# A change to a kernel

A Trainium2 kernel in raw Bass for eight cores. Each change is traced through the code before it is run; then its result is given, and at the end why.

## The inputs

From the reference program:

~~~python
kernel_name = 'mk_decoder_preln_d2_seqx_r8_c76c82'
~~~

The reference program's inputs, by name, type and shape, before any split over the cores:

~~~text
x: float32 [4, 256, 256]
ctx_512: float32 [4, 1601, 64]
L0_attn_W_qkvz: float32 [256, 12288]
L0_attn_W_ba: float32 [256, 64]
L0_attn_conv_w: float32 [8192, 4]
L0_attn_dt_bias: float32 [32]
L0_attn_A_log: float32 [32]
L0_attn_norm_weight: float32 [128]
L0_attn_W_out: float32 [4096, 256]
L0_xattn_Wq: float32 [2048, 256]
L0_xattn_w_kc_q: float32 [16, 128, 192]
L0_xattn_w_kc_kv: float32 [16, 128, 64]
L0_xattn_W_qr: float32 [16, 192, 64]
L0_xattn_W_kr: float32 [16, 64, 64]
L0_xattn_Wo: float32 [256, 2048]
L0_ffn_w_gate: float32 [1024, 256]
L0_ffn_w_up: float32 [1024, 256]
L0_ffn_w_down: float32 [256, 1024]
L1_attn_Wq: float32 [256, 256]
L1_attn_Wk: float32 [64, 256]
L1_attn_Wv: float32 [64, 256]
L1_attn_Wp: float32 [256, 256]
L1_xattn_Wq: float32 [256, 256]
L1_xattn_Wkv_expand: float32 [512, 64]
L1_xattn_Wout: float32 [256, 256]
L1_ffn_gate_weight: float32 [64, 256]
L1_ffn_w_gate: float32 [64, 256, 96]
L1_ffn_w_up: float32 [64, 256, 96]
L1_ffn_w_down: float32 [64, 96, 256]
~~~

## The kernel

This version passes the check below. Parts that the changes do not touch are left out, as marked.

~~~python
from contextlib import ExitStack
import concourse.bass as bass
import concourse.mybir as mybir
F32, BF16 = mybir.dt.float32, mybir.dt.bfloat16
ALU = mybir.AluOpType
ACT = mybir.ActivationFunctionType
AX_X = mybir.AxisListType.X
P = 128
CORES = 8
B, SEQ, D = 4, 256, 256
KD = D // P
C = SEQ // P
# ... lines 13 to 16 left out
class Shared:
    def __init__(self, nc, ctx):
        self.nc, self.ctx = nc, ctx
        self.x = self.sb("x", [P, C, D])
        self.xnT = self.sb("xnT", [P, KD, SEQ])
        self.ident = self.sb("ident", [P, 4, P])
        self.neghalf = self.sb("neghalf", [P, 16])
        self.sems = []
        self.bank = ctx.enter_context(nc.psum_tensor("bank", [P, 8, BANK], F32))
    def sb(self, name, shape):
        return self.ctx.enter_context(self.nc.sbuf_tensor(name, shape, F32))
    def sem(self, name):
        self.sems.append(self.nc.alloc_semaphore(name=name))
        return self.sems[-1]
# ... lines 31 to 38 left out
        def _(sp):
            sp.dma_start(m.x[:], x.rearrange("(c p) d -> p c d", p=P)).then_inc(s_load, 16)
            fetch(sp)
            sp.wait_ge(s_load, 32)
        @block.scalar
        def _(act):
            act.dma_start(m.ident[:], ident4.rearrange("p (n q) -> p n q", n=4)).then_inc(s_load, 16)
        @block.vector
        def _(dve):
            nc.vector.memset(m.neghalf[:], -0.5)
def layer_norm(nc, m, tag, tiles, fetch=None):
# ... lines 50 to 52 left out
    with ExitStack() as tmp:
        def sb(name, shape):
            return tmp.enter_context(nc.sbuf_tensor(f"{tag}_{name}", shape, F32))
# ... lines 56 to 61 left out
                def _(sp):
                    fetch(sp)
            @block.vector
            def _(dve):
                for t in tiles:
                    nc.vector.bn_stats(stat[:, t, :], m.x[:, t, :]).then_inc(s_stat, 1)
                for j, t in enumerate(tiles):
                    dve.wait_ge(s_stat, j + 1)
                    nc.vector.bn_aggr(mv[:, t, :], stat[:, t, :]).then_inc(s_mv, 1)
                dve.wait_ge(s_mv, n)
                nc.vector.tensor_scalar(vare[:, t0:t0 + n], mv[:, t0:t0 + n, 1], 1e-5, None, ALU.add).then_inc(s_eps, 1)
                dve.wait_ge(s_rstd, 1)
                for t in tiles:
                    nc.vector.tensor_scalar(xn[:, t, :], m.x[:, t, :], mv[:, t, 0:1], rstd[:, t:t + 1],
                                            ALU.subtract, ALU.mult).then_inc(s_xn, 1)
            @block.gpsimd
            def _(pool):
                pool.wait_ge(s_eps, 1)
                nc.gpsimd.tensor_tensor(rstd[:, t0:t0 + n], vare[:, t0:t0 + n], m.neghalf[:, 0:n],
                                        ALU.pow).then_inc(s_rstd, 1)
            @block.tensor
            def _(pe):
                for j, t in enumerate(tiles):
                    pe.wait_ge(s_xn, j + 1)
                    for k in range(KD):
                        last = nc.tensor.transpose(m.bank[:, t, P * k:P * k + P], xn[:, t, P * k:P * k + P],
                                                   m.ident[:, 0, :])
                    last.then_inc(s_tr, 1)
            @block.scalar
            def _(act):
                for j, t in enumerate(tiles):
                    act.wait_ge(s_tr, j + 1)
                    nc.scalar.activation(m.xnT[:, :, P * t:P * t + P],
                                         m.bank[:, t, 0:KD * P].rearrange("p (k n) -> p k n", k=KD),
                                         ACT.Copy).then_inc(s_copied, 1)
                act.wait_ge(s_copied, n)
HK, GR, HW = 16, 2, P
HV = HK * GR
TAPS = 4
J = 4
# ... lines 102 to 105 left out
class DeltaGates:
    ROWS = ROUNDS * GR * C * J
    def __init__(self, nc, m, ctx, d, gates):
# ... lines 109 to 111 left out
        def sb(name, shape, dt=F32):
            return ctx.enter_context(nc.sbuf_tensor(f"dg_{name}", shape, dt))
# ... lines 114 to 123 left out
        self.turned = m.bank[0:self.ROWS, 0, 0:P]
# ... lines 125 to 146 left out
    def vector(self, dve):
        v, s = self.nc.vector, self.s
        t, ab, ex, u, den, e0, ln = self.t, self.ab, self.ex, self.u, self.den, self.e0, self.ln
# ... lines 150 to 212 left out
        self.sem, self.n = sem, len(names)
# ... lines 214 to 219 left out
def delta_attention(nc, m, norm, d):
    s_w, s_wz = m.sem("dn_w"), m.sem("dn_wz")
    with ExitStack() as tmp:
        def sb(name, shape):
            return tmp.enter_context(nc.sbuf_tensor(f"dn_{name}", shape, F32))
# ... lines 225 to 233 left out
def delta_rounds(nc, m, d, gates, first_gates, w, wz, s_w, s_wz):
# ... lines 235 to 266 left out
    V = ["ss"] + [("e", g) for g in range(4)] + [("kd", h) for h in range(GR)]
# ... lines 268 to 278 left out
    G = ["r", "nk", "rq", "r2", "c2"]
# ... lines 280 to 318 left out
    def first(e):
# ... lines 320 to 322 left out
    with ExitStack() as tmp:
        def sb(name, shape):
            return tmp.enter_context(nc.sbuf_tensor(f"dn_{name}", shape, F32))
        cw = [sb(f"cw{s}", [P, J, NCH, TAPS]) for s in range(2)]
        wo = sb("wo", [HW, J, GR, D])
        nw = sb("nw", [HW, 1])
        ones = sb("ones", [P, P])
        rows = tmp.enter_context(nc.sbuf_tensor("dn_rows", [3, 4 * J * P], BF16))
# ... lines 331 to 347 left out
        X = sb("X", [P, 4, 4, P])
# ... lines 349 to 353 left out
        S = sb("S", [HW, GR, J, HW])
# ... lines 355 to 357 left out
        qs = sb("qs", [P, GR, J, HW])
# ... lines 359 to 365 left out
            def _(sp):
                for dst, src in ((masks, "masks"), (nw, "nw")):
                    sp.dma_start(dst[:], d["dn_" + src]).then_inc(s_cst, 16)
                for e in range(ROUNDS):
                    s = e % 2
                    sp.wait_ge(vj.sem, vj.after(e - 2, LAST_CONV))
                    sp.dma_start(cw[s][:], d["dn_cw"][e]).then_inc(s_cw[s], 16)
                    if first(e):
                        sp.wait_ge(first_gates.s["r2"], 1)
                    else:
                        sp.wait_ge(pj.sem, pj.after(e - 1, ZJ[-1]))
                        sp.dma_start(wz[:], d["dn_wz"][e]).then_inc(s_wz, 16)
                    sp.wait_ge(pm.sem, pm.after(e - 1, ("a", 3)))
                    for n in range(3):
                        sp.dma_start(rows[n:n + 1, :], first_gates.parts[4 * J * e:4 * J * e + 4 * J, n, :]).then_inc(s_rows, 16)
                    if not last_round(e):
                        sp.wait_ge(pj.sem, pj.after(e, PJ[-1]))
                        sp.dma_start(w[:], d["dn_w"][e + 1]).then_inc(s_w, 16)
                    sp.wait_ge(pm.sem, pm.after(e - 1, ("out", 3)))
                    sp.dma_start(wo[:], d["dn_wo"][e]).then_inc(s_wo, 16)
# ... lines 386 to 635 left out
                            act.wait_ge(pm.sem, pm.after(e - 2, ("qs", GR - 1)))
# ... lines 637 to 721 left out
                        pool.wait_ge(vm.sem, vm.after(e, ("ms", c, h)))
# ... lines 723 to 831 left out
                        t.tensor_tensor(qs[:, h], bank(("qs", h)), cols(eg[:, 1::C, h]), ALU.mult).then_inc(vm.sem, 1)
# ... lines 833 to 842 left out
                        dve.wait_ge(vm.sem, vm.after(e, ("qs", h)))
# ... lines 844 to 853 left out
L, LR, CQ, KW = 64, 64, 192, P
# ... lines 855 to 860 left out
def latent_attention(nc, m, tag, d, fetch_later):
    LEN = d["mla_ctxT"].shape[1]
    LT = (LEN + P - 1) // P
    LAST = LEN - (LT - 1) * P
    UNITS = HEADS * C
    PER = 2 * C
# ... lines 867 to 877 left out
     s_sc, s_nh, s_nm, s_ex, s_tot, s_rc, s_pn, s_tr, s_pa, s_pd, s_pv, s_ctc, s_y, s_x) = (
# ... lines 879 to 882 left out
    with ExitStack() as tmp:
        def sb(name, shape, dt=F32):
            return tmp.enter_context(nc.sbuf_tensor(f"mla_{name}", shape, dt))
# ... lines 886 to 889 left out
        nh, nm = sb("nh", [P, 2, 2]), sb("nm", [P, 2])
        ss, tot, rec = sb("ss", [P, 2, 3]), sb("tot", [P, 2]), sb("rec", [P, 2])
        fold = tmp.enter_context(ExitStack())
        def early(name, shape):
            return fold.enter_context(nc.sbuf_tensor(f"mla_{name}", shape, F32))
# ... lines 895 to 911 left out
        def wo(i, h): return part(tall, KW + D + L, D, i, h)
# ... lines 913 to 926 left out
        with nc.Block() as block:
            @block.sync
            def _(sp):
                fetch_rest(sp)
            @block.tensor
            def _(pe):
                for i in range(PAIRS + 3):
# ... lines 934 to 961 left out
                    if 0 <= n < PAIRS:
# ... lines 963 to 965 left out
                        for k in range(KD):
                            for h in range(2):
                                at = 2 * L * k + L * h
# ... lines 969 to 990 left out
            def _(act):
                for i in range(PAIRS + 3):
# ... lines 993 to 1009 left out
                    if n >= 0:
                        act.wait_ge(s_q, n + 1)
                        nc.scalar.activation(q2[:, 2 * n:2 * n + 2, :],
                                             m.bank[:, 4 + n % 2, :].rearrange("p (h n) -> p h n", h=2),
                                             ACT.Copy).then_inc(s_qc, 1)
            @block.vector
            def _(dve):
                def outputs(i):
                    if i < PAIRS:
                        dve.wait_ge(s_c4, i + 1)
                        nc.vector.tensor_copy(wouts[:, i, :], m.bank[:, 3, 0:D]).then_inc(s_e4, 1)
                    n = i - 2
                    if 0 <= n < PAIRS:
                        dve.wait_ge(s_c3, n + 1)
                        if n >= 2:
                            dve.wait_ge(s_q, n - 1)
# ... lines 1026 to 1029 left out
                def rotate(n):
# ... lines 1031 to 1036 left out
                    elif n == 2:
                        dve.wait_ge(s_kc, 1)
                        dve.wait_ge(s_ks, 1)
                        t.tensor_tensor(rot[:], rot[:], sw, ALU.add).then_inc(s_kt, 1)
# ... lines 1041 to 1051 left out
        PT = sb("PT", [P, 2, LT, PER * P])
        cT = sb("cT", [P, PAIRS, SEQ])
        with nc.Block() as block:
            @block.tensor
            def _(pe):
# ... lines 1057 to 1059 left out
                def scores(u):
                    head, t = u // C, u % C
                    for half in range(2):
                        if u:
                            pe.wait_ge(s_ex, 3 * (u - 1) + (1 if half == 0 else 3))
                        for c in (2 * half, 2 * half + 1):
                            rows, (at, width) = slice(L * (c % 2), L * (c % 2) + L), CHUNKS[c]
                            nc.tensor.matmul(m.bank[:, c, 0:width], q2[rows, head, P * t:P * t + P],
                                             rot[rows, at:at + width], start=True, stop=True).then_inc(s_sc, 1)
                def transposes(v):
                    pe.wait_ge(s_pn, v + 1)
                    if v:
                        pe.wait_ge(s_pa, 2 * v)
                    nc.tensor.transpose(m.bank[0:LAST, 4, 0:P], prob[:, v % 2, P * (LT - 1):LEN],
                                        m.ident[:, 0, :]).then_inc(s_tr, 1)
                    for n, tiles in enumerate(FULL):
                        if n == 0 and v:
                            pe.wait_ge(s_pd, 2 * v)
                        if n == 2:
                            pe.wait_ge(s_pd, 2 * v + 1)
# ... lines 1080 to 1083 left out
                def context(p, tiles):
                    if tiles[0] == 0:
                        pe.wait_ge(s_pa, 2 * PER * (p + 1))
                        pe.wait_ge(s_pd, 2 * PER * (p + 1))
# ... lines 1088 to 1095 left out
                    if tiles[-1] == LT - 1:
                        last.then_inc(s_pv, 1)
                def outputs(pairs):
                    for i in pairs:
                        pe.wait_ge(s_ctc, i + 1)
                        for t in range(C):
                            last = nc.tensor.matmul(m.bank[:, t, 0:D], cT[:, i, P * t:P * t + P], wouts[:, i, :],
                                                    start=(i == 0), stop=(i == PAIRS - 1))
                            if i == PAIRS - 1:
                                last.then_inc(s_y, 1)
                for u in range(UNITS + 1):
# ... lines 1107 to 1110 left out
                    if u == UNITS:
                        pe.wait_ge(s_ex, 3 * UNITS)
# ... lines 1113 to 1120 left out
            def _(pool):
                for u in range(UNITS):
                    pool.wait_ge(s_rc, u + 1)
                    nc.gpsimd.tensor_scalar(prob[:, u % 2, :], prob[:, u % 2, :], rec[:, u % 2:u % 2 + 1], 1.0,
                                            ALU.mult, ALU.mult).then_inc(s_pn, 1)
            @block.scalar
            def _(act):
                def copy(v, n):
                    act.wait_ge(s_tr, 4 * v + n + 2)
                    nc.scalar.activation(PT[:, v // PER % 2, 4 * n:4 * n + 4, P * (v % PER):P * (v % PER) + P],
                                         m.bank[:, 4 + (n + 1) % 3, :].rearrange("p (a t) -> p a t", a=4),
                                         ACT.Copy).then_inc(s_pa, 1)
                for u in range(UNITS + 1):
                    if u < UNITS:
                        act.wait_ge(s_nm, u + 1)
                        if u >= 2:
                            act.wait_ge(s_tr, 4 * u - 4)
                        bias = nm[:, u % 2:u % 2 + 1]
                        nc.scalar.activation(prob[:, u % 2, 0:CUT].rearrange("p (b n) -> p b n", b=2), m.bank[:, 0:2, 0:Q4],
                                             ACT.Exp, bias=bias, accum_out=ss[:, u % 2, 0:1]).then_inc(s_ex, 1)
                        nc.scalar.activation(prob[:, u % 2, CUT:MID], m.bank[:, 2, 0:WIDE],
                                             ACT.Exp, bias=bias, accum_out=ss[:, u % 2, 1:2]).then_inc(s_ex, 1)
                        nc.scalar.activation(prob[:, u % 2, MID:LEN], m.bank[:, 3, 1:WIDE],
                                             ACT.Exp, bias=bias, accum_out=ss[:, u % 2, 2:3]).then_inc(s_ex, 1)
                    if u:
                        v = u - 1
                        if v >= 2 * PER:
                            act.wait_ge(s_pv, v // PER - 1)
                        copy(v, 1)
                        copy(v, 2)
                    if u > PER and u % PER == 0:
                        p = u // PER - 2
                        act.wait_ge(s_pv, p + 1)
                        nc.scalar.activation(cT[:, p, :], m.bank[:, 7, 0:SEQ], ACT.Copy).then_inc(s_ctc, 1)
                act.wait_ge(s_pv, PAIRS)
                nc.scalar.activation(cT[:, PAIRS - 1, :], m.bank[:, 7, 0:SEQ], ACT.Copy).then_inc(s_ctc, 1)
            @block.vector
            def _(dve):
                for u in range(UNITS + 1):
                    if u < UNITS:
                        if u >= 2:
                            dve.wait_ge(s_ex, 3 * u - 3)
                        for half, width in enumerate((Q4, WIDE)):
                            dve.wait_ge(s_sc, 4 * u + 2 * half + 2)
                            nc.vector.tensor_reduce(nh[:, u % 2, half:half + 1], m.bank[:, 2 * half:2 * half + 2, 0:width],
                                                    mybir.AxisListType.XY, ALU.max, negate=True).then_inc(s_nh, 1)
                        dve.wait_ge(s_nh, 2 * u + 2)
                        nc.vector.tensor_tensor(nm[:, u % 2:u % 2 + 1], nh[:, u % 2, 0:1], nh[:, u % 2, 1:2],
                                                ALU.min).then_inc(s_nm, 1)
                    if u:
                        v = u - 1
                        at = slice(P * (v % PER), P * (v % PER) + P)
                        if v >= 2 * PER:
                            dve.wait_ge(s_pv, v // PER - 1)
                        dve.wait_ge(s_tr, 4 * v + 1)
                        nc.vector.tensor_copy(PT[0:LAST, v // PER % 2, LT - 1, at], m.bank[0:LAST, 4, 0:P]).then_inc(s_pd, 1)
                        dve.wait_ge(s_tr, 4 * v + 2)
                        nc.vector.tensor_copy(PT[:, v // PER % 2, 0:4, at],
                                              m.bank[:, 5, :].rearrange("p (a t) -> p a t", a=4)).then_inc(s_pd, 1)
                    if u < UNITS:
                        dve.wait_ge(s_ex, 3 * u + 3)
                        if u >= 2:
                            dve.wait_ge(s_pn, u - 1)
                        nc.vector.tensor_reduce(tot[:, u % 2:u % 2 + 1], ss[:, u % 2, :], AX_X, ALU.add).then_inc(s_tot, 1)
                        dve.wait_ge(s_tot, u + 1)
                        nc.vector.reciprocal(rec[:, u % 2:u % 2 + 1], tot[:, u % 2:u % 2 + 1]).then_inc(s_rc, 1)
                for t in range(C):
                    dve.wait_ge(s_y, t + 1)
                    nc.vector.tensor_tensor(m.x[:, t, :], m.bank[:, t, 0:D], m.x[:, t, :], ALU.add).then_inc(s_x, 1)
HIDDEN = 1024
HB = HIDDEN // P
class MlpWeights:
    def __init__(self, nc, ctx, d):
# ... lines 1194 to 1196 left out
        self.loaded = nc.alloc_semaphore(name="ffn_loaded")
# ... lines 1198 to 1200 left out
def gated_mlp(nc, m, tag, w, fetch_later):
    s_gu, s_sg, s_h, s_y, s_x = (m.sem(f"ffn_{n}") for n in ("gu", "sg", "h", "y", "x"))
    STEPS = HB // 2
    layer_norm(nc, m, tag, range(C), fetch_later)
    with ExitStack() as tmp:
        sg = tmp.enter_context(nc.sbuf_tensor("ffn_silu", [P, 2, 2, SEQ], F32))
# ... lines 1207 to 1209 left out
        with nc.Block() as block:
            @block.tensor
            def _(pe):
# ... lines 1213 to 1221 left out
                def down(e):
# ... lines 1223 to 1228 left out
                    last.then_inc(s_y, 1)
# ... lines 1230 to 1234 left out
                        down(e - 1)
            @block.scalar
            def _(act):
                for e in range(STEPS):
                    act.wait_ge(s_gu, e + 1)
                    if e >= 2:
                        act.wait_ge(s_h, e - 1)
                    nc.scalar.activation(sg[:, e % 2], two(2 * (e % 2)), ACT.Silu).then_inc(s_sg, 1)
            @block.vector
            def _(dve):
                for e in range(STEPS):
                    dve.wait_ge(s_sg, e + 1)
                    if e >= 2:
                        dve.wait_ge(s_y, e - 1)
                    nc.vector.tensor_tensor(hT[:, e % 2], two(2 * (e % 2) + 1), sg[:, e % 2], ALU.mult).then_inc(s_h, 1)
                dve.wait_ge(s_y, STEPS)
                for t in range(C):
# ... lines 1252 to 1257 stand in the diff
        self.held = {n: ctx.enter_context(nc.sbuf_tensor(f"{tag}_{n}", list(src.shape), F32))
                     for n, src in self.names.items()}
        self.loaded = nc.alloc_semaphore(name=f"{tag}_loaded")
    def load(self, eng):
        for n, src in self.names.items():
            eng.dma_start(self.held[n][:], src).then_inc(self.loaded, 16)
class ContextKeys:
    def __init__(self, nc, ctx, weights):
# ... lines 1266 to 1273 stand in the diff
        for g in range(G):
            last = nc.tensor.matmul(m.bank[:, 4 + g // 2, SEQ * (g % 2):SEQ * (g % 2) + SEQ], W["wk"][:, g, 0, 0, :],
                                    W["ctxT"][:, 0, :], start=True, stop=True)
        for c in range(C):
            last = nc.tensor.matmul(m.bank[:, 7, D * c:D * c + D], W["ctxT"][:, 0, P * c:P * c + P], W["wv"][:, 0, :],
                                    start=True, stop=True)
        last.then_inc(self.projected, 1)
    def copy(self, nc, m, act):
        act.wait_ge(self.projected, 1)
# ... lines 1283 to 1289 stand in the diff
    SCALE = float(HD) ** -0.5
    W = weights.held
# ... lines 1292 to 1300 stand in the diff
        def sb(name, shape):
# ... lines 1302 to 1329 stand in the diff
                for v in range(VERSIONS):
                    for g in range(G):
                        for k in range(KD):
                            last = nc.tensor.matmul(queries(v)[:, g], wq[:, g, k, v, :], m.xnT[:, k, own],
                                                    start=(k == 0), stop=(k == KD - 1))
                last.then_inc(s_q, 1)
                if not context:
                    for half in range(2):
                        for v in range(VERSIONS):
                            for a in range(2):
                                for k in range(KD):
                                    last = nc.tensor.matmul(keys(v, half)[:, a], wk[:, 2 * half + a, k, v, :], m.xnT[:, k, :],
                                                            start=(k == 0), stop=(k == KD - 1))
                        last.then_inc(s_k, 1)
                    for c in range(C):
                        for k in range(KD):
                            last = nc.tensor.matmul(m.bank[:, 6 + c, 0:VH * HD], m.xnT[:, k, P * c:P * c + P], wv[:, k, :],
# ... lines 1347 to 1401 stand in the diff
                if context:
# ... lines 1403 to 1409 stand in the diff
                                                    m.bank[:, 6 + c, 0:VH * HD].rearrange("p (h n) -> p h n", h=VH), ACT.Copy)
                    last.then_inc(s_vc, 1)
                    keys_of.copy(nc, m, act)
# ... lines 1413 to 1433 stand in the diff
                if not context:
                    cs = (W["cos"], W["sin"])
                    dve.wait_ge(weights.loaded, 16 * len(weights.names))
                    dve.wait_ge(s_q, 1)
                    for v in range(2):
                        last = nc.vector.tensor_tensor(qprod[:, v], queries(v), cs[v][:, own].unsqueeze(1).to_broadcast([P, G, P]),
                                                       ALU.mult)
                    last.then_inc(s_qp, 1)
                    dve.wait_ge(s_qp, 1)
                    nc.vector.tensor_tensor(qT[:], qprod[:, 0], qprod[:, 1], ALU.add).then_inc(s_qs, 1)
                    for half in range(2):
                        pair = slice(2 * half, 2 * half + 2)
                        dve.wait_ge(s_k, half + 1)
                        for v in range(2):
                            last = nc.vector.tensor_tensor(kprod[:, v, pair, :], keys(v, half),
                                                           cs[v][:].unsqueeze(1).to_broadcast([P, 2, SEQ]), ALU.mult)
                        last.then_inc(s_kp, 1)
# ... lines 1451 to 1475 stand in the diff
EXPERTS, TOP, EW = 64, 8, 96
EG = 4
SLOTS_MOE = 11
STEPS = EXPERTS // EG
GW = EG * EW
HT = GW // P
UPS = KD * 2 * GW
STEP_COLS = UPS + HT * D
class ExpertWeights:
    def __init__(self, nc, ctx, d, slots):
        self.d, self.slots = d, slots
        self.ring = ctx.enter_context(nc.sbuf_tensor("moe_ring", [P, slots, STEP_COLS], F32))
        self.loaded = [nc.alloc_semaphore(name=f"moe_loaded{s}") for s in range(slots)]
        self.route = ctx.enter_context(nc.sbuf_tensor("moe_route", [P, KD, EXPERTS], F32))
        self.route_loaded = nc.alloc_semaphore(name="moe_route_loaded")
    def load(self, eng, e):
        eng.dma_start(self.ring[:, e % self.slots], self.d["m1_w"][e]).then_inc(self.loaded[e % self.slots], 16)
# ... lines 1493 to 1498 left out
    def side(self, e, side, k):
        at = (2 * k + side) * GW
        return self.ring[:, e % self.slots, at:at + GW]
    def down(self, e, c):
        at = UPS + c * D
        return self.ring[:, e % self.slots, at:at + D]
def route(nc, m, w, weight):
    s_lg, s_cp, s_mx, s_rep, s_sel, s_sub, s_exp, s_em, s_sum, s_rec, s_w = (
        m.sem(f"rt_{n}") for n in ("lg", "cp", "mx", "rep", "sel", "sub", "exp", "em", "sum", "rec", "w"))
    with ExitStack() as tmp:
        def sb(name, shape):
            return tmp.enter_context(nc.sbuf_tensor(f"rt_{name}", shape, F32))
        lg, rest, sel, ex, em = (sb(n, [P, EXPERTS]) for n in ("logits", "rest", "sel", "ex", "em"))
        top, tot, rec = sb("top", [P, TOP]), sb("tot", [P, 1]), sb("rec", [P, 1])
        with nc.Block() as block:
            @block.tensor
            def _(pe):
                pe.wait_ge(w.route_loaded, 16)
                for k in range(KD):
                    last = nc.tensor.matmul(m.bank[:, 0, 0:EXPERTS], m.xnT[:, k, P * OWN:P * OWN + P], w.route[:, k, :],
                                            start=(k == 0), stop=(k == KD - 1))
                last.then_inc(s_lg, 1)
            @block.vector
            def _(dve):
                dve.wait_ge(s_lg, 1)
                nc.vector.tensor_copy(lg[:], m.bank[:, 0, 0:EXPERTS]).then_inc(s_cp, 1)
                dve.wait_ge(s_cp, 1)
                nc.vector.max(top[:], lg[:]).then_inc(s_mx, 1)
                dve.wait_ge(s_mx, 1)
                nc.vector.match_replace(rest[:], top[:], lg[:], NEG).then_inc(s_rep, 1)
                nc.vector.tensor_tensor(ex[:], lg[:], top[:, 0:1].to_broadcast([P, EXPERTS]), ALU.subtract).then_inc(s_sub, 1)
                dve.wait_ge(s_rep, 1)
                nc.vector.tensor_tensor(sel[:], rest[:], lg[:], ALU.not_equal).then_inc(s_sel, 1)
                dve.wait_ge(s_exp, 1)
                dve.wait_ge(s_sel, 1)
                nc.vector.tensor_tensor(em[:], ex[:], sel[:], ALU.mult).then_inc(s_em, 1)
                dve.wait_ge(s_em, 1)
                nc.vector.tensor_reduce(tot[:], em[:], AX_X, ALU.add).then_inc(s_sum, 1)
                dve.wait_ge(s_sum, 1)
                nc.vector.reciprocal(rec[:], tot[:]).then_inc(s_rec, 1)
                dve.wait_ge(s_rec, 1)
                nc.vector.tensor_scalar(weight[:], em[:], rec[:], None, ALU.mult).then_inc(s_w, 1)
                dve.wait_ge(s_w, 1)
            @block.scalar
            def _(act):
                act.wait_ge(s_sub, 1)
                nc.scalar.activation(ex[:], ex[:], ACT.Exp).then_inc(s_exp, 1)
def experts(nc, m, norm, w, out, s_out):
    s_gu, s_sg, s_wg, s_h, s_ht, s_htc, s_y, s_x = (
        m.sem(f"moe_{n}") for n in ("gu", "sg", "wg", "h", "ht", "htc", "y", "x"))
    layer_norm(nc, m, norm, [OWN])
    with ExitStack() as tmp:
        def sb(name, shape):
            return tmp.enter_context(nc.sbuf_tensor(f"moe_{name}", shape, F32))
# ... lines 1553 to 1558 left out
        with nc.Block() as block:
            @block.sync
            def _(sp):
                for e in range(w.slots, STEPS):
                    sp.wait_ge(s_y, e - w.slots + 1)
                    w.load(sp, e)
                sp.wait_ge(s_x, 1)
                sp.dma_start(out, m.x[:, OWN, :]).then_inc(s_out, 16)
                sp.wait_ge(s_out, 16)
            @block.tensor
            def _(pe):
# ... lines 1570 to 1586 left out
                def down(e):
# ... lines 1588 to 1591 left out
                    last.then_inc(s_y, 1)
# ... lines 1593 to 1600 left out
            def _(act):
                for e in range(STEPS + 1):
                    if e < STEPS:
                        act.wait_ge(s_gu, e + 1)
                        if e >= 2:
                            act.wait_ge(s_wg, e - 1)
                        nc.scalar.activation(sg[:, e % 2], side(e, 0).rearrange("p (a n) -> p a n", a=EG),
                                             ACT.Silu).then_inc(s_sg, 1)
                    if e:
                        v = e - 1
                        act.wait_ge(s_ht, v + 1)
                        if v >= 2:
                            act.wait_ge(s_y, v - 1)
                        nc.scalar.activation(hT[:, v % 2], m.bank[:, 4 + v % 2, 0:GW].rearrange("p (c t) -> p c t", c=HT),
                                             ACT.Copy).then_inc(s_htc, 1)
            @block.gpsimd
            def _(pool):
                for e in range(STEPS):
                    pool.wait_ge(s_sg, e + 1)
                    if e >= 2:
                        pool.wait_ge(s_h, e - 1)
                    nc.gpsimd.tensor_tensor(wg[:, e % 2], sg[:, e % 2],
                                            weight[:, EG * e:EG * e + EG].unsqueeze(2).to_broadcast([P, EG, EW]),
                                            ALU.mult).then_inc(s_wg, 1)
            @block.vector
            def _(dve):
                for e in range(STEPS):
                    dve.wait_ge(s_wg, e + 1)
                    if e >= 2:
                        dve.wait_ge(s_ht, e - 1)
                    nc.vector.tensor_tensor(h[:, e % 2], side(e, 1), wg[:, e % 2].rearrange("p a n -> p (a n)"),
                                            ALU.mult).then_inc(s_h, 1)
                dve.wait_ge(s_y, STEPS)
                nc.vector.tensor_tensor(m.x[:, OWN, :], m.bank[:, 6, 0:D], m.x[:, OWN, :], ALU.add).then_inc(s_x, 1)
def program(nc, d, out):
    with ExitStack() as ctx:
        m = Shared(nc, ctx)
        s_out = nc.alloc_semaphore(name="out_written")
        delta_attention(nc, m, "ln1", d)
        m.end_layer()
        with ExitStack() as late:
            mask = late.enter_context(nc.sbuf_tensor("mask", [P, SEQ], F32))
            mask_loaded = nc.alloc_semaphore(name="mask_loaded")
# ... lines 1644 to 1646 left out
            def fetch_attentions(sp):
                sp.dma_start(mask[:], d["mask"]).then_inc(mask_loaded, 16)
# ... lines 1649 to 1668 left out
def kernel(**inputs):
# ... lines 1670 to 1674 left out
    arrays = {"ident4": np.tile(np.eye(P, dtype=np.float32), (1, 4))}
    arrays["f0_gate"] = rows_first(inputs["L0_ffn_w_gate"].reshape(HB, P, D).transpose(0, 2, 1))
    arrays["f0_up"] = rows_first(inputs["L0_ffn_w_up"].reshape(HB, P, D).transpose(0, 2, 1))
    arrays["f0_down"] = inputs["L0_ffn_w_down"].T.reshape(HB, P, D).transpose(1, 0, 2)
    arrays["m1_route"] = rows_first(inputs["L1_ffn_gate_weight"].T[None])[:, 0]
    sides = [inputs[n].reshape(STEPS, EG, KD, P, EW).transpose(0, 3, 2, 1, 4).reshape(STEPS, P, KD, 1, GW)
             for n in ("L1_ffn_w_gate", "L1_ffn_w_up")]
    down = inputs["L1_ffn_w_down"].reshape(STEPS, HT, P, D).transpose(0, 2, 1, 3)
    arrays["m1_w"] = np.concatenate([np.concatenate(sides, 3).reshape(STEPS, P, UPS), down.reshape(STEPS, P, -1)], 2)
    def heads32(w, swap):
        w = w.reshape(G, GH, HD, -1)
        if swap:
            w = np.concatenate([w[:, :, HD // 2:], w[:, :, :HD // 2]], 2)
        wide = np.zeros((G, GH, 32, w.shape[3]), w.dtype)
        wide[:, :, :HD] = w
        return wide.reshape(G, P, -1).transpose(0, 2, 1)
    def versions(w):
        return np.stack([rows_first(heads32(w, s)) for s in (False, True)], 3)
    def tiles(w):
# ... lines 1694 to 1704 stand in the diff
    arrays["mla_low"] = np.concatenate([pairs(inputs["L0_xattn_W_qr"].transpose(0, 2, 1)),
                                        pairs(inputs["L0_xattn_W_kr"].transpose(0, 2, 1)), pairs(wcq[:, P:])], -1)
    arrays["mla_tall"] = np.concatenate([pairs(wcq[:, :P]), pairs(inputs["L0_xattn_Wq"].reshape(HEADS, P, D)),
                                         pairs(inputs["L0_xattn_w_kc_kv"]),
                                         pairs(inputs["L0_xattn_Wo"].T.reshape(HEADS, P, D))], -1)
    LEN = inputs["ctx_512"].shape[1]
    inv = (1.0 / np.float32(10000.0) ** (np.arange(0, L, 2, dtype=np.float32) / np.float32(L))).astype(np.float32)
    freqs = np.arange(LEN, dtype=np.float32)[:, None] * inv[None, :]
    sink = np.repeat(np.sin(freqs), 2, axis=-1)
    arrays["mla_cosT"] = np.repeat(np.cos(freqs), 2, axis=-1).T
    arrays["mla_sinT"] = np.concatenate([-sink[:, :L // 2], sink[:, L // 2:]], -1).T
    w = inputs["L0_attn_W_qkvz"].reshape(KD, P, ROUNDS, J, QKV + ZW).transpose(2, 1, 0, 3, 4)
    arrays["dn_w"], arrays["dn_wz"] = w[..., :QKV], w[..., QKV:]
    wba = inputs["L0_attn_W_ba"].reshape(D, HK, 2, GR).transpose(0, 2, 1, 3).reshape(D, 2 * HV)
    arrays["dn_wba"] = tiles(wba)
    arrays["dn_dt"], arrays["dn_alog"] = inputs["L0_attn_dt_bias"], inputs["L0_attn_A_log"]
    cw = inputs["L0_attn_conv_w"].reshape(-1, HW, TAPS)
# ... lines 1722 to 1734 left out
    for core in range(CORES):
        b, n = core // HALVES, core % HALVES
        ctx = inputs["ctx_512"][b]
# ... lines 1738 to 1756 left out
~~~

## The check

Each version is built for the chip and then run in the instruction-level simulator with its race detector on. The run must end, and the outputs must be finite and agree with the reference within bounds. A version can fail by a data race, a semaphore race, a deadlock, NaN or inf, wrong values, a read of memory that it has not written, or a refusal by the build. The simulator fills memory that was never written with NaN and refuses most reads of bytes that still belong to an earlier tile.

## Change 1, to the kernel above

~~~diff
--- before.py
+++ after.py
@@ -1252,6 +1252,7 @@
                     nc.vector.tensor_tensor(m.x[:, t, :], m.bank[:, 4 + t, 0:D], m.x[:, t, :], ALU.add).then_inc(s_x, 1)
                 dve.wait_ge(s_x, C)
 G, GH, HD = 4, 4, 16
+WIDE_HD = 32
 class AttentionWeights:
     def __init__(self, nc, ctx, tag, d, names):
         self.names = {n: d[f"{tag}_{n}"] for n in names.split()}
@@ -1266,8 +1267,8 @@
         self.weights = weights
         self.VH = weights.held["wv"].shape[2] // HD
         self.kT = ctx.enter_context(nc.sbuf_tensor("ctx_kT", [P, G, SEQ], F32))
-        self.V = ctx.enter_context(nc.sbuf_tensor("ctx_V", [P, C, self.VH, HD + 1], F32))
-        self.one, self.projected, self.copied = (nc.alloc_semaphore(name=f"ctx_{n}") for n in ("one", "projected", "copied"))
+        self.V = ctx.enter_context(nc.sbuf_tensor("ctx_V", [P, C, self.VH, WIDE_HD], F32))
+        self.zero, self.projected, self.copied = (nc.alloc_semaphore(name=f"ctx_{n}") for n in ("zero", "projected", "copied"))
     def project(self, nc, m, pe):
         W = self.weights.held
         pe.wait_ge(self.weights.loaded, 16 * len(self.weights.names))
@@ -1283,7 +1284,7 @@
         for half in range(2):
             nc.scalar.activation(self.kT[:, 2 * half:2 * half + 2, :],
                                  m.bank[:, 4 + half, :].rearrange("p (g t) -> p g t", g=2), ACT.Copy)
-        act.wait_ge(self.one, 1)
+        act.wait_ge(self.zero, 1)
         nc.scalar.activation(self.V[:, :, :, 0:HD], m.bank[:, 7, :].rearrange("p (c h n) -> p c h n", c=C, n=HD),
                              ACT.Copy).then_inc(self.copied, 1)
 def causal_attention(nc, m, norm, tag, weights, mask, mask_loaded, context, keys_of):
@@ -1292,9 +1293,9 @@
     wq, wk, wv, wo = W["wq"], W["wk"], W["wv"], W["wo"]
     VERSIONS = wq.shape[3]
     VH = wv.shape[2] // HD
-    (s_q, s_qp, s_qs, s_k, s_kp, s_kk, s_one, s_v, s_vc, s_sc, s_ms, s_nm, s_ex, s_pt, s_ptc, s_pv, s_rc, s_o,
-     s_ot, s_otc, s_y, s_x) = (m.sem(f"{tag}_{n}") for n in (
-         "q qp qs k kp kk one v vc sc ms nm ex pt ptc pv rc o ot otc y x").split())
+    (s_q, s_qp, s_qs, s_k, s_kp, s_kk, s_zero, s_v, s_vc, s_sc, s_ms, s_nm, s_ex, s_rc, s_pn, s_pt, s_pa, s_pd, s_pv,
+     s_otc, s_y, s_x) = (m.sem(f"{tag}_{n}") for n in (
+         "q qp qs k kp kk zero v vc sc ms nm ex rc pn pt pa pd pv otc y x").split())
     own = slice(P * OWN, P * OWN + P)
     layer_norm(nc, m, norm, [OWN] if context else range(C))
     with ExitStack() as tmp:
@@ -1302,28 +1303,29 @@
             return tmp.enter_context(nc.sbuf_tensor(f"{tag}_{name}", shape, F32))
         qT = sb("qT", [P, G, P])
         kT = keys_of.kT if context else sb("kT", [P, G, SEQ])
-        qprod = sb("qprod", [P, 2, G, P])
-        V = keys_of.V if context else sb("V", [P, C, VH, HD + 1])
+        V = keys_of.V if context else sb("V", [P, C, VH, WIDE_HD])
         S = sb("S", [P, G, GH, SEQ])
-        nm = sb("nm", [P, G, GH])
+        qprod = S[:, 0].rearrange("p r n -> p (r n)").rearrange("p (v g t) -> p v g t", v=2, g=G)
+        nm, tot, rec = sb("nm", [P, G, GH]), sb("tot", [P, G, GH]), sb("rec", [P, G, GH])
         PT = sb("PT", [P, 2, C, GH, P])
         kprod = PT[:].rearrange("p v c r n -> p v (c r n)").rearrange("p v (g t) -> p v g t", g=G)
-        rec = sb("rec", [P, GH, 1])
-        O = sb("O", [P, G, GH, HD])
-        OT = sb("OT", [P, KD, P])
+        OT = sb("OT", [P, G, P])
         def queries(version):
             return m.bank[:, version, :].rearrange("p (g t) -> p g t", g=G)
         def keys(version, half):
             return m.bank[:, 2 + 2 * half + version, :].rearrange("p (g t) -> p g t", g=2)
         def score(g):
             return m.bank[:, 0:GH, SEQ * (g % 2):SEQ * (g % 2) + SEQ]
-        pv = m.bank[:, 6, 0:GH * (HD + 1)].rearrange("p (r n) -> p r n", r=GH)
         with nc.Block() as block:
-            if not context:
-                @block.gpsimd
-                def _(pool):
-                    nc.gpsimd.memset(V[:, :, :, HD:HD + 1], 1.0).then_inc(s_one, 1)
-                    nc.gpsimd.memset(keys_of.V[:, :, :, HD:HD + 1], 1.0).then_inc(keys_of.one, 1)
+            @block.gpsimd
+            def _(pool):
+                if not context:
+                    nc.gpsimd.memset(V[:, :, :, HD:WIDE_HD], 0.0).then_inc(s_zero, 1)
+                    nc.gpsimd.memset(keys_of.V[:, :, :, HD:WIDE_HD], 0.0).then_inc(keys_of.zero, 1)
+                for g in range(G):
+                    pool.wait_ge(s_rc, g + 1)
+                    nc.gpsimd.tensor_tensor(S[:, g], S[:, g], rec[:, g].unsqueeze(2).to_broadcast([P, GH, SEQ]),
+                                            ALU.mult).then_inc(s_pn, 1)
             @block.tensor
             def _(pe):
                 pe.wait_ge(weights.loaded, 16 * len(weights.names))
@@ -1347,55 +1349,50 @@
                                                     start=(k == 0), stop=(k == KD - 1))
                     last.then_inc(s_v, 1)
                 pe.wait_ge(s_qs, 1)
-                def scores(p):
-                    if not context:
-                        pe.wait_ge(s_kk, p + 1)
-                    if p:
-                        pe.wait_ge(s_ms, 2 * p)
-                    for g in (2 * p, 2 * p + 1):
-                        for r in range(GH):
-                            rows = slice(32 * r, 32 * r + 32)
-                            last = nc.tensor.matmul(score(g)[:, r], qT[rows, g, :], kT[rows, g, :], start=True, stop=True)
-                            last.then_inc(s_sc, 1)
+                def scores(g):
+                    if not context and g % 2 == 0:
+                        pe.wait_ge(s_kk, g // 2 + 1)
+                    if g >= 2:
+                        pe.wait_ge(s_ms, g - 1)
+                    for r in range(GH):
+                        rows = slice(32 * r, 32 * r + 32)
+                        last = nc.tensor.matmul(score(g)[:, r], qT[rows, g, :], kT[rows, g, :], start=True, stop=True)
+                        last.then_inc(s_sc, 1)
                 def transposes(g):
-                    pe.wait_ge(s_ex, g + 1)
+                    pe.wait_ge(s_pn, g + 1)
                     if g == 0:
                         pe.wait_ge(keys_of.copied, 1)
-                    if g:
-                        pe.wait_ge(s_ptc, C * g)
                     for c in range(C):
+                        if g:
+                            pe.wait_ge((s_pa, s_pd)[c], g)
                         for r in range(GH):
                             last = nc.tensor.transpose(m.bank[:, 4 + c, P * r:P * r + P], S[:, g, r, P * c:P * c + P],
                                                        m.ident[:, 0, :])
                         last.then_inc(s_pt, 1)
                 def outputs(g):
-                    pe.wait_ge(s_ptc, C * g + C)
-                    if g:
-                        pe.wait_ge(s_o, g)
-                    for r in range(GH):
-                        for c in range(C):
-                            last = nc.tensor.matmul(pv[:, r], PT[:, g % 2, c, r, :], V[:, c, (GH * g + r) * VH // (G * GH), :],
+                    for c in range(C):
+                        pe.wait_ge((s_pa, s_pd)[c], g + 1)
+                        for r in range(GH):
+                            last = nc.tensor.matmul(m.bank[WIDE_HD * r:WIDE_HD * r + WIDE_HD, 6, P * g:P * g + P],
+                                                    V[:, c, (GH * g + r) * VH // (G * GH), :], PT[:, g % 2, c, r, :],
                                                     start=(c == 0), stop=(c == C - 1))
                     last.then_inc(s_pv, 1)
                 scores(0)
+                scores(1)
                 if not context:
                     pe.wait_ge(s_kk, 2)
                     pe.wait_ge(s_vc, 1)
                     keys_of.project(nc, m, pe)
-                scores(1)
+                scores(2)
+                scores(3)
                 for g in range(G):
                     transposes(g)
                     if g:
                         outputs(g - 1)
                 outputs(G - 1)
-                pe.wait_ge(s_o, G)
-                for k in range(KD):
-                    last = nc.tensor.transpose(m.bank[:, 7, P * k:P * k + P],
-                                               O[:, 2 * k:2 * k + 2].rearrange("p g r n -> p (g r n)"), m.ident[:, 0, :])
-                last.then_inc(s_ot, 1)
-                pe.wait_ge(s_otc, 1)
-                for k in range(KD):
-                    last = nc.tensor.matmul(m.bank[:, 0, 0:D], OT[:, k, :], wo[:, k, :], start=(k == 0), stop=(k == KD - 1))
+                for g in range(G):
+                    pe.wait_ge(s_otc, g + 1)
+                    last = nc.tensor.matmul(m.bank[:, 0, 0:D], OT[:, g, :], wo[:, g, :], start=(g == 0), stop=(g == G - 1))
                 last.then_inc(s_y, 1)
             @block.scalar
             def _(act):
@@ -1403,7 +1400,7 @@
                     act.wait_ge(s_q, 1)
                     nc.scalar.activation(qT[:], queries(0), ACT.Copy).then_inc(s_qs, 1)
                 else:
-                    act.wait_ge(s_one, 1)
+                    act.wait_ge(s_zero, 1)
                     act.wait_ge(s_v, 1)
                     for c in range(C):
                         last = nc.scalar.activation(V[:, c, :, 0:HD],
@@ -1413,21 +1410,25 @@
                 def exponentials(g):
                     act.wait_ge(s_nm, g + 1)
                     for r in range(GH):
-                        last = nc.scalar.activation(S[:, g, r, :], S[:, g, r, :], ACT.Exp, bias=nm[:, g, r:r + 1])
+                        last = nc.scalar.activation(S[:, g, r, :], S[:, g, r, :], ACT.Exp, bias=nm[:, g, r:r + 1],
+                                                    accum_out=tot[:, g, r:r + 1])
                     last.then_inc(s_ex, 1)
                 def turned(g):
                     if g >= 2:
                         act.wait_ge(s_pv, g - 1)
-                    for c in range(C):
-                        act.wait_ge(s_pt, C * g + c + 1)
-                        nc.scalar.activation(PT[:, g % 2, c], m.bank[:, 4 + c, :].rearrange("p (r t) -> p r t", r=GH),
-                                             ACT.Copy).then_inc(s_ptc, 1)
+                    act.wait_ge(s_pt, C * g + 1)
+                    nc.scalar.activation(PT[:, g % 2, 0], m.bank[:, 4, :].rearrange("p (r t) -> p r t", r=GH),
+                                         ACT.Copy).then_inc(s_pa, 1)
+                def context_of(g):
+                    act.wait_ge(s_pv, g + 1)
+                    nc.scalar.activation(OT[:, g, :], m.bank[:, 6, P * g:P * g + P], ACT.Copy).then_inc(s_otc, 1)
                 for g in range(G):
                     exponentials(g)
-                    turned(g)
-                act.wait_ge(s_ot, 1)
-                nc.scalar.activation(OT[:], m.bank[:, 7, 0:KD * P].rearrange("p (k t) -> p k t", k=KD),
-                                     ACT.Copy).then_inc(s_otc, 1)
+                    if g:
+                        turned(g - 1)
+                turned(G - 1)
+                for g in range(G):
+                    context_of(g)
             @block.vector
             def _(dve):
                 dve.wait_ge(mask_loaded, 16)
@@ -1451,25 +1452,34 @@
                         dve.wait_ge(s_kp, half + 1)
                         nc.vector.tensor_tensor(kT[:, pair, :], kprod[:, 0, pair, :], kprod[:, 1, pair, :],
                                                 ALU.add).then_inc(s_kk, 1)
-                def softmax_in(p):
-                    dve.wait_ge(s_sc, 2 * GH * (p + 1))
-                    for g in (2 * p, 2 * p + 1):
-                        nc.vector.scalar_tensor_tensor(out=S[:, g], in0=score(g), scalar=SCALE,
-                                                       in1=mask[:].unsqueeze(1).to_broadcast([P, GH, SEQ]),
-                                                       op0=ALU.mult, op1=ALU.add).then_inc(s_ms, 1)
-                    for g in (2 * p, 2 * p + 1):
-                        dve.wait_ge(s_ms, g + 1)
-                        nc.vector.tensor_reduce(nm[:, g], S[:, g], AX_X, ALU.max, negate=True).then_inc(s_nm, 1)
-                def normalise(g):
-                    dve.wait_ge(s_pv, g + 1)
-                    nc.vector.reciprocal(rec[:], pv[:, :, HD:HD + 1]).then_inc(s_rc, 1)
-                    dve.wait_ge(s_rc, g + 1)
-                    nc.vector.tensor_tensor(O[:, g], pv[:, :, 0:HD], rec[:].to_broadcast([P, GH, HD]),
-                                            ALU.mult).then_inc(s_o, 1)
-                for p in range(G // 2):
-                    softmax_in(p)
-                for g in range(G):
-                    normalise(g)
+                def softmax_in(g):
+                    dve.wait_ge(s_sc, GH * (g + 1))
+                    nc.vector.scalar_tensor_tensor(out=S[:, g], in0=score(g), scalar=SCALE,
+                                                   in1=mask[:].unsqueeze(1).to_broadcast([P, GH, SEQ]),
+                                                   op0=ALU.mult, op1=ALU.add).then_inc(s_ms, 1)
+                    dve.wait_ge(s_ms, g + 1)
+                    nc.vector.tensor_reduce(nm[:, g], S[:, g], AX_X, ALU.max, negate=True).then_inc(s_nm, 1)
+                def reciprocals(g):
+                    dve.wait_ge(s_ex, g + 1)
+                    nc.vector.reciprocal(rec[:, g], tot[:, g]).then_inc(s_rc, 1)
+                def turned(g):
+                    if g >= 2:
+                        dve.wait_ge(s_pv, g - 1)
+                    dve.wait_ge(s_pt, C * g + 2)
+                    nc.vector.tensor_copy(PT[:, g % 2, 1], m.bank[:, 5, :].rearrange("p (r t) -> p r t", r=GH)
+                                          ).then_inc(s_pd, 1)
+                softmax_in(0)
+                softmax_in(1)
+                reciprocals(0)
+                softmax_in(2)
+                reciprocals(1)
+                softmax_in(3)
+                turned(0)
+                reciprocals(2)
+                turned(1)
+                reciprocals(3)
+                turned(2)
+                turned(3)
                 dve.wait_ge(s_y, 1)
                 nc.vector.tensor_tensor(m.x[:, OWN, :], m.bank[:, 0, 0:D], m.x[:, OWN, :], ALU.add).then_inc(s_x, 1)
                 dve.wait_ge(s_x, 1)
@@ -1694,11 +1704,15 @@
         return w.reshape(KD, P, w.shape[1]).transpose(1, 0, 2)
     arrays["a1_wq"] = versions(inputs["L1_attn_Wq"])
     arrays["a1_wk"] = versions(np.repeat(inputs["L1_attn_Wk"].reshape(G, 1, HD, D), GH, 1))
-    arrays["a1_wv"], arrays["a1_wo"] = tiles(inputs["L1_attn_Wv"].T), tiles(inputs["L1_attn_Wp"].T)
+    def outputs32(w):
+        wide = np.zeros((G, GH, WIDE_HD, D), w.dtype)
+        wide[:, :, :HD] = w.T.reshape(G, GH, HD, D)
+        return wide.reshape(G, P, D).transpose(1, 0, 2)
+    arrays["a1_wv"], arrays["a1_wo"] = tiles(inputs["L1_attn_Wv"].T), outputs32(inputs["L1_attn_Wp"])
     arrays["x1_wq"] = rows_first(heads32(inputs["L1_xattn_Wq"], False))[:, :, :, None]
     arrays["x1_wk"] = heads32(inputs["L1_xattn_Wkv_expand"][:D], False).transpose(1, 0, 2)[:, :, None, None]
     arrays["x1_wv"] = inputs["L1_xattn_Wkv_expand"][D:].T[:, None]
-    arrays["x1_wo"] = tiles(inputs["L1_xattn_Wout"].T)
+    arrays["x1_wo"] = outputs32(inputs["L1_xattn_Wout"])
     def pairs(w):
         return w.reshape(PAIRS, 2, w.shape[1], w.shape[2]).transpose(0, 2, 1, 3).reshape(PAIRS, w.shape[1], -1)
     wcq = inputs["L0_xattn_w_kc_q"].transpose(0, 2, 1)
~~~

### Trace

1. Hunks in order.
- `WIDE_HD = 32` is added.
- `ContextKeys.V` goes from 17 to 32 columns per head, and `one` becomes `zero`.
- `copy` waits on `zero`.
- The semaphore tuple drops `s_one`, `s_ptc`, `s_o`, `s_ot` and adds `s_zero`, `s_pn`, `s_pa`, `s_pd`.
- `qprod` becomes a view of `S[:, 0]`. `tot` and a `rec` of [P,G,GH] appear, `OT` is [P,G,P], and `O` and `pv` go.
- Pool zeroes the padding columns, then multiplies `S[:, g]` by `rec`.
- PE: `scores(g)` is issued per group instead of per pair, `transposes` waits on `s_pn`, and `outputs` writes transposed context into bank 6 at column `P * g`, with four 32-partition strips.
- ACT: `accum_out` into `tot`, a copy of bank 4 only, and four `context_of` copies from bank 6.
- DVE: per-group `softmax_in`, `reciprocals`, and a copy of bank 5.
- Host: `wo` is padded to [P,G,D].

2. Names and shapes. `names` holds 22 words: q qp qs k kp kk zero v vc sc ms nm ex rc pn pt pa pd pv otc y x. The tuple has 22 targets in the same order. `qprod`: `S[:, 0]` is 4*256 = 1024 floats and the view needs 2*4*128 = 1024. `outputs32` gives w.T as (4,4,16,D) inside (4,4,32,D), then [128,4,D], which `wo[:, g, :]` indexes.

3. Does `qprod` collide with the scores in `S[:, 0]`? The DVE reads `qprod` in the add that increments `s_qs`. `softmax_in(0)` overwrites `S[:, 0]` after `dve.wait_ge(s_sc, 4)`, and PE issues those matmuls after `pe.wait_ge(s_qs, 1)`. The add is complete by then. In context mode `qprod` is unused.

4. Padding bytes. Pool writes V columns 16..31. ACT waits `s_zero` before writing 0..15 and signals `s_vc`, which PE waits on before `project`. `keys_of.V` is covered by `act.wait_ge(self.zero, 1)` ahead of `copied`, and `transposes(0)` waits `keys_of.copied`. Every column of the stationary operand is written before `outputs(0)`.

5. Does the semaphore graph stall?
- `scores(0)` and `scores(1)` give `s_sc`=8. `softmax_in(0)` and `softmax_in(1)` give `s_ms`=2, which releases `scores(2)` (wants 1) and `scores(3)` (wants 2).
- ACT `exponentials(0)` gives `s_ex`=1, `reciprocals(0)` gives `s_rc`=1, Pool gives `s_pn`=1, and `transposes(0)` runs.
- Middle: `transposes(2)` needs `s_pn`=3, from `reciprocals(2)`, which needs `s_ex`=3. ACT issues `exponentials(2)` after `turned(0)`, which needs `s_pt`=1. It also needs `s_pa`=2 from ACT `turned(1)` and `s_pd`=2 from DVE `turned(1)`. Both follow from `transposes(1)`.
- Last: ACT `turned(3)` needs `s_pv`=2, from `outputs(1)`, which PE issues before `transposes(3)`. `context_of(3)` needs `s_pv`=4.
No cycle appears.

6. Softmax data path. `tot` is read after `s_ex`, incremented by the last of four in-order ACT instructions. Pool waits `s_rc`, so S is exponentiated before it multiplies. Its operands are all SBUF, legal for GpSimd. The maximum was taken before the in-place exponential because ACT waits `s_nm`.

7. Accumulation in bank 6. `outputs(g)` runs c outer and r inner, `start=(c == 0)`. Strip r occupies partitions 32r..32r+31. The Trainium skill's PSUM page limits the start flag's clearing to the bank in the quadrants written, so the start for r=1 leaves r=0's bits set. Each group of columns closes before the next g starts, so the arithmetic holds.

8. Who shares banks 0..3 now? `score(g)` is `m.bank[:, 0:GH, SEQ * (g % 2):SEQ * (g % 2) + SEQ]`: g=0 takes columns 0..255 of banks 0 to 3, g=1 columns 256..511 of the same four banks, on all 128 partitions. PE issues `scores(0)` then `scores(1)` directly. For g=1, `g % 2 == 0` is false and `g >= 2` is false, so no wait is met. The DVE starts `softmax_in(0)` on `dve.wait_ge(s_sc, GH * (g + 1))`, that is 4, reached when the fourth matmul of g=0 completes. The read covers banks 0 to 3 while PE matmuls of g=1 write those banks.

9. Could an order still exist between those? The DVE read waits for only four increments; `scores(1)` supplies increments 5 to 8. PE waits for no `s_ms` before `scores(1)`. Neither side waits for the other. Disjoint columns do not help: the Trainium skill's PSUM page counts two engines on one bank and quadrant as a collision at different addresses too, with no arbitration. The removed code had `dve.wait_ge(s_sc, 2 * GH * (p + 1))`, both halves written before the read, and `pe.wait_ge(s_ms, 2 * p)`, both halves read before the next write. Both waits went with the pairing.

10. The same pattern recurs at g=2. `pe.wait_ge(s_ms, g - 1)` asks for 1: only `softmax_in(0)`'s read is finished. PE writes columns 0..255 of banks 0 to 3 while `softmax_in(1)` may be reading columns 256..511. For g=3 it asks for 2, while `softmax_in(2)` needs `s_sc`=12, already available after `scores(2)`, so it can read beside `scores(3)`.

11. Bank 6 is open as well. After `turned(G - 1)` ACT runs `context_of(0)` on `act.wait_ge(s_pv, g + 1)` = 1, long met. PE's `outputs(3)` starts on `s_pa`=4, which ACT's own `turned(3)` has just raised, and on `s_pd` for c=1. So ACT may read bank 6 columns 0..127 while PE writes columns 384..511 of that bank on the same quadrants. Nothing orders `context_of(0)` after `outputs(3)`.

12. Remaining places. For the transposes and their copies, bank 4 belongs to PE and ACT under `s_pa`, bank 5 to PE and DVE under `s_pd`, and the PT slot g%2 is guarded by `s_pv >= g - 1` on both copying engines. The final product in bank 0 follows `s_otc`, which follows all score reads. SBUF: `ctx_V` and the two `wo` grow while `qprod` and `O` go. The total sits in left-out lines and cannot be formed.

13. Weighing. The dataflow, shapes and wait counts hold, and no deadlock or wrong value is seen. The first fault met is in steps 8 and 9: PE writing one half of banks 0 to 3 while the DVE reads the other half, unordered in either direction and met in the first attention of layer 1. Bank 6 comes later. The forecast is a data race in the form of a PSUM bank conflict. The remaining doubt is whether the detector works by bank or only by bytes.

Verdict before the run: it fails with a data race (chance of passing: 13 in 100).

### Result

The version failed with a data race.

~~~text
PsumBankConflict: PSUM bank conflict (core 0): DVE READ(bank) and the earlier PE WRITE(bank) both use PSUM bank 0, partitions 0-31, and nothing orders them: the earlier instruction is PE instruction #3084 and engine DVE is only synchronized with PE instructions through #3083.
Prior Instruction I-8023 :  PE Matmult out=[dt.float32@bank_set+256:[[4096, 128], [1, 256]]] in=[dt.float32@att_kT_set+256:[[1024, 32], [1, 256]], dt.float32@att_qT_set+128:[[512, 32], [1, 128]]] start_tensor_calc=True stop_tensor_calc=True tile_size=(32, 128) tile_position=(0, 0)  update:S[att_sc]++1
Current Instruction I-8207 : DVE TensorScalarPtr wait:S[att_sc]>=4 out=[dt.float32@att_S_set:[[4096, 128], [1, 1024]]] in=[dt.float32@bank_set:[[4096, 128], [512, 4], [1, 256]], 0.25, dt.float32@mask_set:[[256, 128], [0, 4], [1, 256]]] op0=AluOpType.mult reverse0=False op1=AluOpType.add reverse1=False apply_transpose=False is_tensor_scalar_addr=False is_scalar_tensor_tensor=True is_tensor_tensor_scan=False negate_second_output=False  update:S[att_ms]++1
~~~

## Trying a fix

Steps 8 and 9 found it: PE #3084 (`bank_set+256`, `scores(1)`) writes bank 0 beside the DVE read gated by `att_sc` >= 4. Heads keep separate banks because their row tiles differ; the patch brings the pair's waits back. Steps 10 and 11 name the same slip at `s_ms` and `context_of`.

~~~diff
--- before.py
+++ after.py
@@ -1354,5 +1354,5 @@
                         pe.wait_ge(s_kk, g // 2 + 1)
                     if g >= 2:
-                        pe.wait_ge(s_ms, g - 1)
+                        pe.wait_ge(s_ms, 2)
                     for r in range(GH):
                         rows = slice(32 * r, 32 * r + 32)
@@ -1421,5 +1421,5 @@
                                          ACT.Copy).then_inc(s_pa, 1)
                 def context_of(g):
-                    act.wait_ge(s_pv, g + 1)
+                    act.wait_ge(s_pv, G)
                     nc.scalar.activation(OT[:, g, :], m.bank[:, 6, P * g:P * g + P], ACT.Copy).then_inc(s_otc, 1)
                 for g in range(G):
@@ -1454,5 +1454,5 @@
                                                 ALU.add).then_inc(s_kk, 1)
                 def softmax_in(g):
-                    dve.wait_ge(s_sc, GH * (g + 1))
+                    dve.wait_ge(s_sc, 2 * GH * (g // 2 + 1))
                     nc.vector.scalar_tensor_tensor(out=S[:, g], in0=score(g), scalar=SCALE,
                                                    in1=mask[:].unsqueeze(1).to_broadcast([P, GH, SEQ]),
~~~

The DVE now waits for 8 or 16 increments, and PE waits for two reads before the second pair, so banks 0 to 3 alternate cleanly. ACT reads bank 6 only after all four `outputs`. No cycle appears: `scores(2)` and `scores(3)` precede every transpose, and `outputs(3)` needs only the earlier `turned(3)` copies. No tile grows. A second fault in the new data path or in left-out lines remains the doubt. Chance of passing: 88 in 100.

The patched version passed the check.

The pass confirms that the patched order satisfies the detector and that no semaphore wait stalls; it was not run on a chip. The patch cures the fault. It gives up the overlap of one group's score matmuls with its partner's read, and of `context_of` with `outputs(2)` and `outputs(3)`. The sentence on ACT and bank 6 above holds for `context_of` alone: the copy of `m.bank[:, 6 + c, 0:VH * HD]` into `V` reads that bank earlier. The steps per group and the transposed output stay. The hunks at `s_ms` and `s_pv` were not tested alone, so neither is proven necessary by the run.

## Why change 1 failed

The deciding rule comes from the message and the Trainium skill's PSUM page: ownership is by bank and quadrant, not by address. Before the change, `dve.wait_ge(s_sc, 2 * GH * (p + 1))` and `pe.wait_ge(s_ms, 2 * p)` gave each pair of groups that ownership in turn. On a chip (not run) that page measures such an overlap, disjoint columns included, as an error with colliding reads mostly wrong, so a run is harmed whenever the two overlap.

The trace in hindsight. The forecast before the first run was right, by the right cause; steps 8 and 9 decided it. Step 13's doubt whether the detector works by bank is settled by `both use PSUM bank 0, partitions 0-31`, said of two operands at disjoint columns.

Step 10's overlaps at groups 2 and 3, and step 11's in bank 6, were not reached by the failing run; the code supports them. The patched version has neither: PE and DVE take banks 0 to 3 in turns of two groups, and `context_of` reads bank 6 only at `s_pv` 4. Step 12 left the SBUF total open because of left-out lines; the build evidently got past it.

To carry over. When a paired PSUM stage is split into single steps, list which steps of different engines share a bank and a quadrant, and check that every two of them, reads and writes alike, are ordered one way or the other, even at disjoint columns.
